# A change to a kernel

A Trainium2 kernel in Tile. Each change is traced through the code before it is run; then its result is given, and at the end why.

## The inputs

The reference program's inputs, by name, type and shape:

~~~text
L0_attn_X: float32 [4, 512, 512]
L0_attn_ln_w: float32 [512]
L0_attn_ln_b: float32 [512]
L0_attn_W_in: float32 [512, 1536]
L0_attn_W_out: float32 [512, 512]
L0_ffn_gate_w: float32 [512, 64]
L0_ffn_bias: float32 [64]
L0_ffn_w_gate: float32 [64, 512, 192]
L0_ffn_w_up: float32 [64, 512, 192]
L0_ffn_w_down: float32 [64, 192, 512]
L0_ffn_ws_gate: float32 [512, 192]
L0_ffn_ws_up: float32 [512, 192]
L0_ffn_ws_down: float32 [192, 512]
~~~

## The kernel

This version passes the check below. Parts that the changes do not touch are left out, as marked.

~~~python
import math
from contextlib import ExitStack
import concourse.bass as bass
import concourse.tile as tile
from concourse import mybir
from concourse.masks import make_identity
from concourse._compat import with_exitstack
F32 = mybir.dt.float32
BF = mybir.dt.bfloat16
U32 = mybir.dt.uint32
AF = mybir.ActivationFunctionType
ALU = mybir.AluOpType
AX = mybir.AxisListType
P = 128
B, S, D = 4, 512, 512
T = B * S
NT = T // P
TPB = S // P
DC = D // P
H, DH = 16, 32
ROT = DH // 2
E, K, F = 64, 6, 192
G, KG = 8, 4
EG = E // G
FH = F // 2
# ... lines 26 to 32 stand in the diff
                   w_gate, w_up, w_down, ws_gate, ws_up, ws_down, rope, out):
    nc = tc.nc
    X = X.flatten_outer_dims()
    out = out.flatten_outer_dims()
    const = ctx.enter_context(tc.tile_pool(name="const", bufs=1))
    wide = ctx.enter_context(tc.tile_pool(name="wide", bufs=1))
    small = ctx.enter_context(tc.tile_pool(name="small", bufs=4))
    psA = ctx.enter_context(tc.tile_pool(name="psA", bufs=2, space=bass.MemoryType.PSUM))
    psB = ctx.enter_context(tc.tile_pool(name="psB", bufs=2, space=bass.MemoryType.PSUM))
    psC = ctx.enter_context(tc.tile_pool(name="psC", bufs=1, space=bass.MemoryType.PSUM))
    psD = ctx.enter_context(tc.tile_pool(name="psD", bufs=3, space=bass.MemoryType.PSUM))
    dram = ctx.enter_context(tc.tile_pool(name="dram", bufs=1, space=bass.MemoryType.DRAM))
    x = []
    for t in range(NT):
        xt = wide.tile([P, D], F32, tag=f"x{t}", name=f"x{t}")
        nc.sync.dma_start(xt, X[t * P:(t + 1) * P, :])
        x.append(xt)
    ident = const.tile([P, P], F32, name="ident")
    make_identity(nc, ident)
    ones = const.tile([P, P], BF, name="ones")
    nc.gpsimd.memset(ones, 1.0)
    before = const.tile([P, P], BF, name="before")
    nc.gpsimd.affine_select(out=before, in_=ones, compare_op=ALU.is_gt, fill=0.0, base=0,
                            pattern=[[1, P]], channel_multiplier=-1)
    ones8 = const.tile([P, G, G], F32, name="ones8")
    nc.gpsimd.memset(ones8, 1.0)
    lower = const.tile([P, G, G], F32, name="lower")
    nc.gpsimd.affine_select(out=lower, in_=ones8, compare_op=ALU.is_gt, fill=0.0, base=0,
                            pattern=[[1, G], [-1, G]], channel_multiplier=0)
# ... lines 62 to 82 stand in the diff
    wout = const.tile([P, DC, D], F32, name="wout")
    lnw_b = const.tile([P, D], F32, name="lnw_b")
    lnb_b = const.tile([P, D], F32, name="lnb_b")
    rope_sb = const.tile([P, TPB, 2 * ROT], F32, name="rope_sb")
    def norm_stats(rows):
        n = len(rows)
        st = small.tile([P, n, 6], F32, tag="st", name="st")
        mv = small.tile([P, n, 2], F32, tag="mv", name="mv")
        for i, r in enumerate(rows):
            nc.vector.bn_stats(st[:, i, :], r)
            nc.vector.bn_aggr(mv[:, i, :], st[:, i, :])
        v = small.tile([P, n], F32, tag="v", name="v")
        nc.vector.tensor_scalar(v, mv[:, :, 1], EPS, None, ALU.add)
        sd = small.tile([P, n], F32, tag="sd", name="sd")
        nc.scalar.activation(sd, v, AF.Sqrt)
        r0 = small.tile([P, n], F32, tag="r0", name="r0")
        nc.vector.reciprocal(r0, sd)
        c = small.tile([P, n], F32, tag="c", name="c")
        nc.vector.tensor_mul(c, v, r0)
        nc.vector.tensor_mul(c, c, r0)
        nc.vector.tensor_scalar(c, c, -0.5, 1.5, ALU.mult, ALU.add)
        rs = small.tile([P, n], F32, tag="rs", name="rs")
        nc.vector.tensor_mul(rs, r0, c)
        return mv, rs
    def normalize(dst, src, mv, rs, i):
        nc.vector.tensor_scalar(dst, src, mv[:, i, 0:1], rs[:, i:i + 1], ALU.subtract, ALU.mult)
    def transposed(dst, src, n, w, rows, pool, copy):
        ps = pool.tile([P, 512], F32, tag="ps", name="ps_t")
        view = ps[:w, :n * rows].rearrange("p (c r) -> p c r", c=n)
        for c in range(n):
            nc.tensor.transpose(view[:, c, :], src[:, c * w:(c + 1) * w], ident[:rows, :rows])
        copy(dst, view)
    def gated(gu, rows, pool):
        sg = pool.tile([P, F], F32, tag="sg", name="sg")
        nc.scalar.activation(sg[:rows], gu[:rows, 0:F], AF.Sigmoid)
        nc.vector.tensor_mul(sg[:rows], sg[:rows], gu[:rows, 0:F])
# ... lines 119 to 157 stand in the diff
                    transposed(hT, h, 2, FH, P, psB, nc.scalar.copy)
                    so = psD.tile([P, 512], F32, tag="ps", name="so")
                    for c in range(2):
# ... lines 161 to 322 stand in the diff
            ap = s.enter_context(tc.tile_pool(name="ap", bufs=4))
            for b in range(B):
                qT = qp.tile([P, DC, S], F32, tag="qT", name="qT")
                kT = qp.tile([P, DC, S], F32, tag="kT", name="kT")
                v = qp.tile([P, TPB, D], F32, tag="v", name="v")
                xs = [x[b * TPB + i] for i in range(TPB)]
                mv, rs = norm_stats(xs)
                ls = []
                for i in range(TPB):
                    l = qp.tile([P, D], F32, tag=f"l{i}", name=f"l{i}", bufs=1)
                    normalize(l, xs[i], mv, rs, i)
                    nc.gpsimd.tensor_add(xs[i], xs[i], l)
                    ls.append(l)
                mv, rs = norm_stats(ls)
                for i in range(TPB):
                    l = ls[i]
                    normalize(l, l, mv, rs, i)
                    nc.gpsimd.tensor_mul(l, l, lnw_b)
                    nc.gpsimd.tensor_add(l, l, lnb_b)
                    lT = ap.tile([P, DC, P], F32, tag="lT", name="lT")
                    transposed(lT, l, DC, P, P, psA, nc.scalar.copy)
                    cosb = rope_sb[:, i, 0:ROT].unsqueeze(1).to_broadcast([P, H, ROT])
                    sinb = rope_sb[:, i, ROT:2 * ROT]
                    for n in range(3):
                        pq = psD.tile([P, 512], F32, tag="ps", name="pq")
                        for c in range(DC):
                            nc.tensor.matmul(pq, lhsT=lT[:, c, :], rhs=win[:, c, n * D:(n + 1) * D],
                                             start=c == 0, stop=c == DC - 1)
                        if n == 2:
                            nc.scalar.copy(v[:, i, :], pq)
                            continue
                        pv = pq.rearrange("p (h d) -> p h d", h=H)
                        qk = ap.tile([P, H, DH], F32, tag="qk", name="qk")
                        rt = ap.tile([P, H, ROT], F32, tag="rt", name="rt")
                        nc.vector.tensor_tensor(qk[:, :, 0:ROT], pv[:, :, 0:ROT], cosb, ALU.mult)
                        for o in range(2):
                            nc.vector.tensor_tensor(
                                rt[:, :, o:ROT:2], pv[:, :, 1 - o:ROT:2],
                                sinb[:, o:ROT:2].unsqueeze(1).to_broadcast([P, H, ROT // 2]), ALU.mult)
                        nc.scalar.copy(qk[:, :, ROT:DH], pv[:, :, ROT:DH])
                        nc.vector.tensor_add(qk[:, :, 0:ROT], qk[:, :, 0:ROT], rt)
                        to = (qT, kT)[n][:, :, i * P:(i + 1) * P]
                        qkf = qk.rearrange("p h d -> p (h d)")
                        if n == 0:
                            transposed(to, qkf, DC, P, P, psA, lambda d, f: nc.scalar.activation(
                                d, f, AF.Copy, scale=1.0 / math.sqrt(DH)))
                        else:
                            transposed(to, qkf, DC, P, P, psA, nc.vector.tensor_copy)
                sums = [qp.tile([P, H], F32, tag=f"sums{q}", name=f"sums{q}") for q in range(TPB)]
                cx = {}
                def probs(q, h):
                    c, j = divmod(h, P // DH)
                    rows = slice(j * DH, (j + 1) * DH)
                    sc = psD.tile([P, 512], F32, tag="ps", name="sc")
                    nc.tensor.matmul(sc, lhsT=qT[rows, c, q * P:(q + 1) * P], rhs=kT[rows, c, :],
                                     start=True, stop=True)
                    nm = small.tile([P, 1], F32, tag="nm", name="nm")
                    nc.vector.tensor_reduce(nm, sc, AX.X, ALU.max, negate=True)
                    pr = ap.tile([P, S], F32, tag="p", name="p")
                    nc.scalar.activation(pr, sc, AF.Exp, bias=nm, accum_out=sums[q][:, h:h + 1])
                    return q, h, pr
                def turned(q, h, pr):
                    pT = ap.tile([P, TPB, P], F32, tag="pT", name="pT")
                    transposed(pT, pr, TPB, P, P, (psA, psB)[h % 2],
                               nc.vector.tensor_copy if h % 4 else nc.scalar.copy)
                    return q, h, pT
                def values(q, h, pT):
                    if h == 0:
                        cx[q] = psC.tile([P, 512], F32, tag="ps", name="cx")
                    for i in range(TPB):
                        nc.tensor.matmul(cx[q][:, h * DH:(h + 1) * DH], lhsT=pT[:, i, :],
                                         rhs=v[:, i, h * DH:(h + 1) * DH],
                                         start=i == 0, stop=i == TPB - 1)
                    if h == H - 1:
                        project(q)
                def project(q):
                    rc = small.tile([P, H], F32, tag="rc", name="rc")
                    nc.vector.reciprocal(rc, sums[q])
                    cs = ap.tile([P, H, DH], F32, tag="cs", name="cs")
                    nc.vector.tensor_tensor(cs, cx.pop(q).rearrange("p (h d) -> p h d", h=H),
                                            rc.unsqueeze(2).to_broadcast([P, H, DH]), ALU.mult)
                    cT = ap.tile([P, DC, P], F32, tag="cT", name="cT")
                    transposed(cT, cs.rearrange("p h d -> p (h d)"), DC, P, P, psD, nc.scalar.copy)
                    po = psD.tile([P, 512], F32, tag="ps", name="po")
                    for c in range(DC):
                        nc.tensor.matmul(po, lhsT=cT[:, c, :], rhs=wout[:, c, :],
                                         start=c == 0, stop=c == DC - 1)
                    nc.vector.tensor_add(xs[q], xs[q], po)
                heads = [(q, h) for q in range(TPB) for h in range(H)]
                pr, pt = {}, {}
                for n in range(len(heads) + 3):
                    if n < len(heads):
                        pr[n] = probs(*heads[n])
                    if 0 <= n - 2 < len(heads):
                        pt[n - 2] = turned(*pr.pop(n - 2))
                    if n >= 3:
                        values(*pt.pop(n - 3))
# ... lines 420 to 430 left out
def _rope_table():
# ... lines 432 to 434 left out
    ang = np.arange(S, dtype=f)[:, None] * inv[None, :]
    cos, sin = np.repeat(np.cos(ang), 2, axis=1), np.repeat(np.sin(ang), 2, axis=1)
    sin[:, 0::2] *= f(-1.0)
    return np.ascontiguousarray(np.concatenate([cos, sin], axis=1).astype(f))
def kernel(**inputs):
# ... lines 440 to 448 left out
    for name, a in given.items():
        arrays[f"in_{name}_dram"] = a
        args.append(nc.dram_tensor(f"in_{name}_dram", a.shape, _mybir.dt.from_np(a.dtype), kind="ExternalInput").ap())
    args.append(nc.dram_tensor("out_0_dram", (B, S, D), _mybir.dt.float32, kind="ExternalOutput").ap())
# ... lines 453 to 456 left out
~~~

## The check

Each version is built for the chip and then run in the instruction-level simulator with its race detector on. The run must end, and the outputs must be finite and agree with the reference within bounds. A version can fail by a data race, a semaphore race, a deadlock, NaN or inf, wrong values, a read of memory that it has not written, or a refusal by the build. The simulator fills memory that was never written with NaN and refuses most reads of bytes that still belong to an earlier tile. Tile gives a tile its slot at its first write; tiles of one tag take their slots in the order in which the code first writes them, while other ready work may be reordered; a deadlock over slots is found when the kernel is built.

## Change 1, to the kernel above

~~~diff
--- before.py
+++ after.py
@@ -26,7 +26,9 @@
 CAP = 96
 NEG = -3.0e38
 EPS = 1e-5
-FAR = 4096.0
+ENT = 16
+NOSLOT = 1.0e6
+AHEAD = 3
 W_SCALE = 0.5 * 2.5
 @with_exitstack
 def macaron_kernel(ctx: ExitStack, tc: tile.TileContext, X, ln_w, ln_b, W_in, W_out, gate_w, bias,
@@ -62,21 +64,18 @@
     iota_e = const.tile([P, E], F32, name="iota_e")
     nc.gpsimd.iota(iota_e, pattern=[[1, E]], base=0, channel_multiplier=0,
                    allow_small_or_imprecise_dtypes=True)
-    slots = const.tile([P, CAP], F32, name="slots")
-    nc.gpsimd.iota(slots, pattern=[[1, CAP]], base=-int(FAR), channel_multiplier=0,
-                   allow_small_or_imprecise_dtypes=True)
-    tid = const.tile([P, NT, 2], BF, name="tid")
-    nc.gpsimd.iota(tid[:, :, 0], pattern=[[0, NT]], base=0, channel_multiplier=1,
-                   allow_small_or_imprecise_dtypes=True)
-    nc.gpsimd.iota(tid[:, :, 1], pattern=[[1, NT]], base=0, channel_multiplier=0,
-                   allow_small_or_imprecise_dtypes=True)
+    empty = const.tile([CAP, ENT], F32, name="empty")
+    nc.gpsimd.memset(empty, 0.0)
+    nc.gpsimd.iota(empty[:, 0:1].bitcast(U32), pattern=[[0, 1]], base=T, channel_multiplier=1)
+    zero = const.tile([CAP, D], F32, name="zero")
+    nc.gpsimd.memset(zero, 0.0)
     gw = const.tile([P, DC, E], F32, name="gw")
-    nc.scalar.dma_start(gw, gate_w.rearrange("(c p) e -> p c e", p=P))
+    nc.scalar.dma_start(gw, gate_w.rearrange("(p c) e -> p c e", c=DC))
     bias_b = const.tile([P, E], F32, name="bias_b")
     nc.scalar.dma_start(bias_b, bias.partition_broadcast(P))
     wsgu = const.tile([P, DC, 2 * F], F32, name="wsgu")
-    nc.scalar.dma_start(wsgu[:, :, 0:F], ws_gate.rearrange("(c p) f -> p c f", p=P))
-    nc.scalar.dma_start(wsgu[:, :, F:2 * F], ws_up.rearrange("(c p) f -> p c f", p=P))
+    nc.scalar.dma_start(wsgu[:, :, 0:F], ws_gate.rearrange("(p c) f -> p c f", c=DC))
+    nc.scalar.dma_start(wsgu[:, :, F:2 * F], ws_up.rearrange("(p c) f -> p c f", c=DC))
     wsd = const.tile([FH, 2, D], F32, name="wsd")
     nc.scalar.dma_start(wsd, ws_down.rearrange("(c p) d -> p c d", p=FH))
     win = const.tile([P, DC, 3 * D], F32, name="win")
@@ -119,39 +118,152 @@
         h = pool.tile([P, F], F32, tag="h", name="h")
         nc.vector.tensor_mul(h[:rows], sg[:rows], gu[:rows, F:2 * F])
         return h
+    queue = [dram.tile([E * CAP, ENT], F32, tag=f"queue{i}", name=f"queue{i}") for i in range(2)]
+    xn_d = [dram.tile([T + CAP, D], F32, tag=f"xn_d{i}", name=f"xn_d{i}") for i in range(2)]
+    total = [dram.tile([T + CAP, D], F32, tag=f"total{i}", name=f"total{i}") for i in range(2)]
+    for i in range(2):
+        nc.scalar.dma_start(queue[i].rearrange("(e p) r -> p e r", p=CAP),
+                            empty.unsqueeze(1).to_broadcast([CAP, E, ENT]))
+        nc.scalar.dma_start(xn_d[i][T:T + CAP, :], zero)
+        nc.scalar.dma_start(total[i][T:T + CAP, :], zero)
+    SENT = mybir.DependencyInfo(mybir.DependencyClass.Sync, mybir.DependencyReason.DATA)
     def ffn(layer):
-        xn_d = dram.tile([T, D], F32, tag=f"xn_d{layer}", name=f"xn_d{layer}")
-        eo_d = dram.tile([E * CAP, D], F32, tag=f"eo_d{layer}", name=f"eo_d{layer}")
         with ExitStack() as s:
             keep = s.enter_context(tc.tile_pool(name=f"keep{layer}", bufs=1))
-            wp = s.enter_context(tc.tile_pool(name=f"wp{layer}", bufs=3))
+            rp = s.enter_context(tc.tile_pool(name=f"rp{layer}", bufs=2))
+            wp = s.enter_context(tc.tile_pool(name=f"wp{layer}", bufs=AHEAD + 1))
             ep = s.enter_context(tc.tile_pool(name=f"ep{layer}", bufs=2))
-            loaded = {}
+            loaded, rows, sent = {}, {}, []
             def load_expert(e):
-                wgu = wp.tile([P, DC, 2 * F], F32, tag="wgu", name="wgu")
-                nc.sync.dma_start(wgu[:, :, 0:F], w_gate[e].rearrange("(c p) f -> p c f", p=P))
-                nc.sync.dma_start(wgu[:, :, F:2 * F], w_up[e].rearrange("(c p) f -> p c f", p=P))
+                wgu = wp.tile([P, 2, DC, F], F32, tag="wgu", name="wgu")
+                nc.sync.dma_start(wgu[:, 0], w_gate[e].rearrange("(p c) f -> p c f", c=DC))
+                nc.sync.dma_start(wgu[:, 1], w_up[e].rearrange("(p c) f -> p c f", c=DC))
                 wd = wp.tile([FH, 2, D], F32, tag="wd", name="wd")
                 nc.sync.dma_start(wd, w_down[e].rearrange("(c p) d -> p c d", p=FH))
                 loaded[e] = (wgu, wd)
-            scores = keep.tile([P, NT, E], F32, name="scores")
-            for g in range(NT // TPB):
+            for e in range(AHEAD):
+                load_expert(e)
+            before_g = keep.tile([P, E], BF, name="before_g")
+            nc.vector.memset(before_g, 0.0)
+            def route(g):
+                ent = rp.tile([P, TPB, K, ENT], F32, tag="ent", name="ent")
+                nc.gpsimd.memset(ent, 0.0)
+                xTs = []
                 mv, rs = norm_stats([x[g * TPB + i] for i in range(TPB)])
+                lg = psD.tile([P, 512], F32, tag="ps", name="lg")
                 for i in range(TPB):
                     t = g * TPB + i
-                    xn = ep.tile([P, D], F32, tag="xn", name="xn")
-                    normalize(xn, x[t], mv, rs, i)
-                    nc.gpsimd.dma_start(xn_d[t * P:(t + 1) * P, :], xn)
-                    xT = ep.tile([P, DC, P], F32, tag="xT", name="xT")
+                    xn = rp.tile([P, D], F32, tag="xn", name="xn", bufs=3)
+                    normalize(xn.rearrange("p (c q) -> p q c", c=DC),
+                              x[t].rearrange("p (q c) -> p q c", c=DC), mv, rs, i)
+                    nc.sync.dma_start(xn_d[layer][t * P:(t + 1) * P, :], xn)
+                    xT = rp.tile([P, DC, P], F32, tag="xT", name="xT", bufs=6)
                     transposed(xT, xn, DC, P, P, psA, nc.scalar.copy)
-                    lg = psD.tile([P, 512], F32, tag="ps", name="lg")
+                    xTs.append(xT)
                     for c in range(DC):
-                        nc.tensor.matmul(lg[:, :E], lhsT=xT[:, c, :], rhs=gw[:, c, :],
+                        nc.tensor.matmul(lg[:, i * E:(i + 1) * E], lhsT=xT[:, c, :], rhs=gw[:, c, :],
                                          start=c == 0, stop=c == DC - 1)
-                    nc.scalar.activation(scores[:, t, :], lg[:, :E], AF.Sigmoid)
+                scores = rp.tile([P, TPB, E], F32, tag="scores", name="scores")
+                nc.scalar.activation(scores.rearrange("p t e -> p (t e)"), lg[:, :TPB * E], AF.Sigmoid)
+                sb = rp.tile([P, TPB, E], F32, tag="sb", name="sb")
+                nc.vector.tensor_tensor(sb, scores, bias_b.unsqueeze(1).to_broadcast([P, TPB, E]), ALU.add)
+                gs = sb.rearrange("p t (g e) -> p (t g) e", g=G)
+                m1 = rp.tile([P, TPB * G, 4], F32, tag="m1", name="m1")
+                m2 = rp.tile([P, TPB * G, 4], F32, tag="m2", name="m2")
+                mt = rp.tile([P, TPB * G, 2], F32, tag="mt", name="mt")
+                nc.vector.tensor_tensor(m1, gs[:, :, 0:4], gs[:, :, 4:8], ALU.max)
+                nc.vector.tensor_tensor(m2, gs[:, :, 0:4], gs[:, :, 4:8], ALU.min)
+                for w in (2, 1):
+                    nc.vector.tensor_tensor(mt[:, :, 0:w], m1[:, :, 0:w], m1[:, :, w:2 * w], ALU.min)
+                    nc.vector.tensor_tensor(m1[:, :, 0:w], m1[:, :, 0:w], m1[:, :, w:2 * w], ALU.max)
+                    nc.vector.tensor_tensor(m2[:, :, 0:w], m2[:, :, 0:w], m2[:, :, w:2 * w], ALU.max)
+                    nc.vector.tensor_tensor(m2[:, :, 0:w], m2[:, :, 0:w], mt[:, :, 0:w], ALU.max)
+                grp = rp.tile([P, TPB, G], F32, tag="grp", name="grp")
+                nc.vector.tensor_add(grp.rearrange("p t g -> p (t g)"), m1[:, :, 0], m2[:, :, 0])
+                other = grp.unsqueeze(2).to_broadcast([P, TPB, G, G])
+                own = grp.unsqueeze(3).to_broadcast([P, TPB, G, G])
+                gt = rp.tile([P, TPB, G, G], F32, tag="gt", name="gt")
+                eq = rp.tile([P, TPB, G, G], F32, tag="eq", name="eq")
+                nc.vector.tensor_tensor(gt, other, own, ALU.is_gt)
+                nc.vector.tensor_tensor(eq, other, own, ALU.is_equal)
+                eqv = eq.rearrange("p t g j -> p t (g j)")
+                nc.vector.tensor_tensor(
+                    eqv, eqv, lower.rearrange("p g j -> p (g j)").unsqueeze(1).to_broadcast([P, TPB, G * G]),
+                    ALU.mult)
+                nc.vector.tensor_add(gt, gt, eq)
+                rank = rp.tile([P, TPB, G], F32, tag="rank", name="rank")
+                nc.vector.tensor_reduce(rank, gt, AX.X, ALU.add)
+                inn = rp.tile([P, TPB * G], F32, tag="inn", name="inn")
+                off = rp.tile([P, TPB * G], F32, tag="off", name="off")
+                rankf = rank.rearrange("p t g -> p (t g)")
+                nc.vector.tensor_scalar(inn, rankf, float(KG), None, ALU.is_lt)
+                nc.vector.tensor_scalar(off, rankf, float(KG), NEG, ALU.is_ge, ALU.mult)
+                nc.vector.tensor_tensor(gs, gs, inn.unsqueeze(2).to_broadcast([P, TPB * G, EG]), ALU.mult)
+                nc.vector.tensor_tensor(gs, gs, off.unsqueeze(2).to_broadcast([P, TPB * G, EG]), ALU.add)
+                top = rp.tile([P, TPB, 8], F32, tag="top", name="top")
+                topi = rp.tile([P, TPB, 8], U32, tag="topi", name="topi")
+                for i in range(TPB):
+                    nc.vector.max(top[:, i, :], sb[:, i, :])
+                    nc.vector.max_index(topi[:, i, :], top[:, i, :], sb[:, i, :])
+                idf = rp.tile([P, K, TPB], F32, tag="idf", name="idf")
+                nc.vector.tensor_copy(idf, topi[:, :, 0:K].rearrange("p t k -> p k t"))
+                oh = rp.tile([P, K, TPB * E], BF, tag="oh", name="oh")
+                M = rp.tile([P, TPB, E], BF, tag="M", name="M")
+                for k in range(K):
+                    nc.vector.tensor_tensor(oh[:, k].rearrange("p (t e) -> p t e", t=TPB),
+                                            iota_e.unsqueeze(1).to_broadcast([P, TPB, E]),
+                                            idf[:, k, :].unsqueeze(2).to_broadcast([P, TPB, E]), ALU.is_equal)
+                Mf = M.rearrange("p t e -> p (t e)")
+                nc.vector.tensor_add(Mf, oh[:, 0], oh[:, 1])
+                for k in range(2, K):
+                    nc.vector.tensor_add(Mf, Mf, oh[:, k])
+                Ms = rp.tile([P, TPB, E], BF, tag="Ms", name="Ms")
+                nc.vector.tensor_copy(Ms[:, 0, :], before_g)
+                for i in range(1, TPB):
+                    nc.vector.tensor_add(Ms[:, i, :], Ms[:, i - 1, :], M[:, i - 1, :])
+                if g < NT // TPB - 1:
+                    nc.vector.tensor_add(before_g, Ms[:, TPB - 1, :], M[:, TPB - 1, :])
+                pp = psD.tile([P, 512], F32, tag="ps", name="pp")
+                nc.tensor.matmul(pp[:, :TPB * E], lhsT=before, rhs=Mf, start=True, stop=False)
+                nc.tensor.matmul(pp[:, :TPB * E], lhsT=ones, rhs=Ms.rearrange("p t e -> p (t e)"),
+                                 start=False, stop=True)
+                sk = rp.tile([P, TPB, K], F32, tag="sk", name="sk")
+                pk = rp.tile([P, TPB, K], F32, tag="pk", name="pk")
+                sf = scores.rearrange("p t e -> p (t e)")
+                for of, to in ((sf, sk), (pp[:, :TPB * E], pk)):
+                    pr = rp.tile([P, K, TPB * E], F32, tag="pr", name="pr", bufs=1)
+                    nc.vector.tensor_tensor(pr, oh, of.unsqueeze(1).to_broadcast([P, K, TPB * E]), ALU.mult)
+                    nc.vector.tensor_reduce(to.rearrange("p t k -> p k t"),
+                                            pr.rearrange("p k (t e) -> p k t e", t=TPB), AX.X, ALU.add)
+                den = rp.tile([P, TPB], F32, tag="den", name="den")
+                nc.vector.tensor_reduce(den, sk, AX.X, ALU.add)
+                nc.vector.reciprocal(den, den)
+                nc.vector.tensor_scalar(den, den, W_SCALE, None, ALU.mult)
+                nc.vector.tensor_tensor(ent[:, :, :, 1], sk, den.unsqueeze(2).to_broadcast([P, TPB, K]), ALU.mult)
+                for k in range(K):
+                    nc.gpsimd.iota(ent[:, :, k, 0].bitcast(U32), pattern=[[P, TPB]], base=g * S, channel_multiplier=1)
+                full = rp.tile([P, TPB, K], F32, tag="full", name="full")
+                nc.vector.tensor_scalar(full, pk, float(CAP), NOSLOT, ALU.is_ge, ALU.mult)
+                nc.vector.tensor_tensor(pk, pk, full, ALU.add)
+                slot = rp.tile([P, TPB, K], U32, tag="slot", name="slot")
+                nc.vector.scalar_tensor_tensor(slot, idf.rearrange("p k t -> p t k"), float(CAP), pk,
+                                               ALU.mult, ALU.add)
+                for i in range(TPB):
+                    for k in range(K):
+                        ins = nc.gpsimd.indirect_dma_start(
+                            out=queue[layer], in_=ent[:, i, k, :], in_offset=None,
+                            out_offset=bass.IndirectOffsetOnAxis(ap=slot[:, i, k:k + 1], axis=0),
+                            bounds_check=E * CAP - 1, oob_is_err=False).ins
+                        tc.declare_no_dep(ins, group=f"sent{layer}", reason="entries of their own")
+                        tc.add_to_no_dep_group(f"sent{layer}", ins)
+                        sent.append(ins)
+                return xTs
+            def shared(g, xTs):
+                for i in range(TPB):
+                    t = g * TPB + i
                     gu = psD.tile([P, 512], F32, tag="ps", name="gu_s")
                     for c in range(DC):
-                        nc.tensor.matmul(gu[:, :2 * F], lhsT=xT[:, c, :], rhs=wsgu[:, c, :],
+                        nc.tensor.matmul(gu[:, :2 * F], lhsT=xTs[i][:, c, :], rhs=wsgu[:, c, :],
                                          start=c == 0, stop=c == DC - 1)
                     h = gated(gu, P, ep)
                     hT = ep.tile([FH, 2, P], F32, tag="hT", name="hT_s")
@@ -161,162 +273,69 @@
                         nc.tensor.matmul(so, lhsT=hT[:, c, :], rhs=wsd[:, c, :],
                                          start=c == 0, stop=c == 1)
                     nc.vector.scalar_tensor_tensor(x[t], so, 0.5, x[t], ALU.mult, ALU.add)
-            for e in range(2):
-                load_expert(e)
-            sb = keep.tile([P, NT, E], F32, tag="w0", name="sb")
-            nc.vector.tensor_tensor(sb, scores, bias_b.unsqueeze(1).to_broadcast([P, NT, E]), ALU.add)
-            gs = sb.rearrange("p t (g e) -> p (t g) e", g=G)
-            m1 = keep.tile([P, NT * G, 4], F32, name="m1")
-            m2 = keep.tile([P, NT * G, 4], F32, name="m2")
-            mt = keep.tile([P, NT * G, 2], F32, name="mt")
-            nc.vector.tensor_tensor(m1, gs[:, :, 0:4], gs[:, :, 4:8], ALU.max)
-            nc.vector.tensor_tensor(m2, gs[:, :, 0:4], gs[:, :, 4:8], ALU.min)
-            for w in (2, 1):
-                nc.vector.tensor_tensor(mt[:, :, 0:w], m1[:, :, 0:w], m1[:, :, w:2 * w], ALU.min)
-                nc.vector.tensor_tensor(m1[:, :, 0:w], m1[:, :, 0:w], m1[:, :, w:2 * w], ALU.max)
-                nc.vector.tensor_tensor(m2[:, :, 0:w], m2[:, :, 0:w], m2[:, :, w:2 * w], ALU.max)
-                nc.vector.tensor_tensor(m2[:, :, 0:w], m2[:, :, 0:w], mt[:, :, 0:w], ALU.max)
-            grp = keep.tile([P, NT, G], F32, name="grp")
-            nc.vector.tensor_add(grp.rearrange("p t g -> p (t g)"), m1[:, :, 0], m2[:, :, 0])
-            other = grp.unsqueeze(2).to_broadcast([P, NT, G, G])
-            own = grp.unsqueeze(3).to_broadcast([P, NT, G, G])
-            gt = keep.tile([P, NT, G, G], F32, tag="w1", name="gt")
-            eq = keep.tile([P, NT, G, G], F32, tag="w2", name="eq")
-            nc.vector.tensor_tensor(gt, other, own, ALU.is_gt)
-            nc.vector.tensor_tensor(eq, other, own, ALU.is_equal)
-            eqv = eq.rearrange("p t g j -> p t (g j)")
-            nc.vector.tensor_tensor(
-                eqv, eqv, lower.rearrange("p g j -> p (g j)").unsqueeze(1).to_broadcast([P, NT, G * G]),
-                ALU.mult)
-            nc.vector.tensor_add(gt, gt, eq)
-            rank = keep.tile([P, NT, G], F32, name="rank")
-            nc.vector.tensor_reduce(rank, gt, AX.X, ALU.add)
-            inn = keep.tile([P, NT * G], F32, name="inn")
-            off = keep.tile([P, NT * G], F32, name="off")
-            rankf = rank.rearrange("p t g -> p (t g)")
-            nc.vector.tensor_scalar(inn, rankf, float(KG), None, ALU.is_lt)
-            nc.vector.tensor_scalar(off, rankf, float(KG), NEG, ALU.is_ge, ALU.mult)
-            nc.vector.tensor_tensor(gs, gs, inn.unsqueeze(2).to_broadcast([P, NT * G, EG]), ALU.mult)
-            nc.vector.tensor_tensor(gs, gs, off.unsqueeze(2).to_broadcast([P, NT * G, EG]), ALU.add)
-            top = keep.tile([P, NT, 8], F32, name="top")
-            topi = keep.tile([P, NT, 8], U32, name="topi")
-            for t in range(NT):
-                nc.vector.max(top[:, t, :], sb[:, t, :])
-                nc.vector.max_index(topi[:, t, :], top[:, t, :], sb[:, t, :])
-            idf = keep.tile([P, K, NT], F32, name="idf")
-            nc.vector.tensor_copy(idf, topi[:, :, 0:K].rearrange("p t k -> p k t"))
-            oh = keep.tile([P, K, NT, E], BF, name="oh")
-            M = keep.tile([P, NT, E], BF, name="M")
-            for k in range(K):
-                nc.vector.tensor_tensor(oh[:, k], iota_e.unsqueeze(1).to_broadcast([P, NT, E]),
-                                        idf[:, k, :].unsqueeze(2).to_broadcast([P, NT, E]), ALU.is_equal)
-                if k == 1:
-                    nc.vector.tensor_add(M, oh[:, 0], oh[:, 1])
-                elif k > 1:
-                    nc.vector.tensor_add(M, M, oh[:, k])
-            Ms = keep.tile([P, NT, E], BF, name="Ms")
-            nc.vector.memset(Ms[:, 0, :], 0.0)
-            for t in range(1, NT):
-                nc.vector.tensor_add(Ms[:, t, :], Ms[:, t - 1, :], M[:, t - 1, :])
-            pos = keep.tile([P, NT, E], F32, tag="w0", name="pos")
-            posm = keep.tile([P, NT, E], F32, tag="w1", name="posm")
-            for hf in range(2):
-                tt = slice(hf * NT // 2, (hf + 1) * NT // 2)
-                pp = psD.tile([P, 512], F32, tag="ps", name="pp")
-                nc.tensor.matmul(pp, lhsT=before, rhs=M[:, tt, :].rearrange("p t e -> p (t e)"),
-                                 start=True, stop=False)
-                nc.tensor.matmul(pp, lhsT=ones, rhs=Ms[:, tt, :].rearrange("p t e -> p (t e)"),
-                                 start=False, stop=True)
-                nc.scalar.copy(pos[:, tt, :].rearrange("p t e -> p (t e)"), pp)
-            nc.vector.scalar_tensor_tensor(posm, M, -FAR, pos, ALU.mult, ALU.add)
-            rowi = keep.tile([P, NT, K], U32, name="rowi")
-            wk = keep.tile([P, NT, K], F32, name="wk")
-            def combine_plan():
-                sk = keep.tile([P, NT, K], F32, name="sk")
-                pk = keep.tile([P, NT, K], F32, name="pk")
-                for k in range(K):
-                    for of, to in ((scores, sk), (pos, pk)):
-                        pr = keep.tile([P, NT, E], F32, tag="w2", name="pr")
-                        nc.vector.tensor_mul(pr, oh[:, k], of)
-                        nc.vector.tensor_reduce(to[:, :, k], pr, AX.X, ALU.add)
-                den = keep.tile([P, NT], F32, name="den")
-                nc.vector.tensor_reduce(den, sk, AX.X, ALU.add)
-                nc.vector.reciprocal(den, den)
-                nc.vector.tensor_scalar(den, den, W_SCALE, None, ALU.mult)
-                nc.vector.tensor_tensor(sk, sk, den.unsqueeze(2).to_broadcast([P, NT, K]), ALU.mult)
-                nc.vector.scalar_tensor_tensor(wk, pk, float(CAP), sk, ALU.is_lt, ALU.mult)
-                nc.vector.tensor_scalar(pk, pk, float(CAP - 1), None, ALU.min)
-                nc.vector.scalar_tensor_tensor(rowi, idf.rearrange("p k t -> p t k"), float(CAP), pk,
-                                               ALU.mult, ALU.add)
-            toki = keep.tile([CAP, E], U32, name="toki")
-            NG = 4
-            def queues(e0):
-                pi = psC.tile([P, 512], F32, tag="ps", name="pi")
-                for j in range(NG):
-                    sel = ep.tile([P, NT, CAP], BF, tag="sel", name="sel")
-                    nc.vector.tensor_tensor(sel, slots.unsqueeze(1).to_broadcast([P, NT, CAP]),
-                                            posm[:, :, e0 + j].unsqueeze(2).to_broadcast([P, NT, CAP]),
-                                            ALU.is_equal)
-                    for t in range(NT):
-                        nc.tensor.matmul(pi[:CAP, 2 * j:2 * j + 2], lhsT=sel[:, t, :], rhs=tid[:, t, :],
-                                         start=t == 0, stop=t == NT - 1)
-                pf = ep.tile([CAP, NG, 2], F32, tag="pf", name="pf")
-                nc.vector.tensor_copy(pf, pi[:CAP, :2 * NG].rearrange("p (j two) -> p j two", two=2))
-                nc.vector.scalar_tensor_tensor(toki[:, e0:e0 + NG], pf[:, :, 1], float(P), pf[:, :, 0],
-                                               ALU.mult, ALU.add)
-            bufs = {}
-            def gather(e):
-                buf = wp.tile([CAP, D], F32, tag="buf", name="buf")
+                    nc.scalar.dma_start(total[layer][t * P:(t + 1) * P, :], x[t])
+            for g in range(NT // TPB):
+                shared(g, route(g))
+            NQ = 8
+            entries = []
+            def load_entries(n):
+                en = keep.tile([CAP, NQ, ENT], F32, name=f"en{n}")
+                ins = nc.sync.dma_start(en, queue[layer].rearrange("(e p) r -> p e r", p=CAP)[:, n * NQ:(n + 1) * NQ, :])
+                for to in sent:
+                    tc.add_manual_dep(ins.ins, to.name, SENT, reason="all entries are in place")
+                entries.append(en)
+            def load_rows(e):
+                xr = wp.tile([CAP, D], F32, tag="xr", name="xr", bufs=4)
+                en = entries[e // NQ]
                 nc.gpsimd.indirect_dma_start(
-                    out=buf, out_offset=None, in_=xn_d,
-                    in_offset=bass.IndirectOffsetOnAxis(ap=toki[:, e:e + 1], axis=0))
-                bufs[e] = buf
+                    out=xr, out_offset=None, in_=xn_d[layer],
+                    in_offset=bass.IndirectOffsetOnAxis(ap=en[:, e % NQ, 0:1].bitcast(U32), axis=0))
+                rows[e] = xr
             def expert_in(e):
                 wgu, wd = loaded[e]
                 bT = ep.tile([P, DC, CAP], F32, tag="bT", name="bT")
-                transposed(bT, bufs.pop(e), DC, P, CAP, psA, nc.vector.tensor_copy)
+                transposed(bT, rows.pop(e), DC, P, CAP, psA, nc.vector.tensor_copy)
                 gu = psD.tile([P, 512], F32, tag="ps", name="gu")
                 for c in range(DC):
-                    nc.tensor.matmul(gu[:CAP, :2 * F], lhsT=bT[:, c, :], rhs=wgu[:, c, :],
+                    nc.tensor.matmul(gu[:CAP, :2 * F].rearrange("p (w f) -> p w f", w=2),
+                                     lhsT=bT[:, c, :], rhs=wgu[:, :, c, :],
                                      start=c == 0, stop=c == DC - 1)
                 return gated(gu, CAP, ep)
             def expert_out(e, h):
                 wgu, wd = loaded.pop(e)
+                en = entries[e // NQ][:, e % NQ, :]
                 hT = ep.tile([FH, 2, CAP], F32, tag="hT", name="hT")
                 transposed(hT, h[:CAP], 2, FH, CAP, psB, nc.scalar.copy)
                 eo = psD.tile([P, 512], F32, tag="ps", name="eo")
                 for c in range(2):
                     nc.tensor.matmul(eo[:CAP], lhsT=hT[:, c, :], rhs=wd[:, c, :],
                                      start=c == 0, stop=c == 1)
-                ob = wp.tile([CAP, D], F32, tag="ob", name="ob")
-                nc.scalar.copy(ob, eo[:CAP])
-                nc.scalar.dma_start(eo_d[e * CAP:(e + 1) * CAP, :], ob)
-            queues(0)
-            for e in range(2):
-                gather(e)
+                ob = wp.tile([CAP, D], F32, tag="ob", name="ob", bufs=4)
+                nc.scalar.activation(ob, eo[:CAP], AF.Copy, scale=en[:, 1:2])
+                nc.gpsimd.indirect_dma_start(
+                    out=total[layer], in_=ob, in_offset=None,
+                    out_offset=bass.IndirectOffsetOnAxis(ap=en[:, 0:1].bitcast(U32), axis=0),
+                    compute_op=ALU.add)
+            for n in range(E // NQ):
+                load_entries(n)
+            load_rows(0)
+            load_rows(1)
             last = None
             for e in range(E):
-                if e % NG == 0 and e + NG < E:
-                    queues(e + NG)
+                if e + AHEAD < E:
+                    load_expert(e + AHEAD)
                 if e + 2 < E:
-                    load_expert(e + 2)
-                    gather(e + 2)
+                    load_rows(e + 2)
                 h = expert_in(e)
                 if last is not None:
                     expert_out(*last)
                 last = (e, h)
-                if e == NG:
-                    combine_plan()
             expert_out(*last)
             for t in range(NT):
-                for k in range(K):
-                    row = wp.tile([P, D], F32, tag="row", name="row", bufs=8)
-                    nc.gpsimd.indirect_dma_start(
-                        out=row, out_offset=None, in_=eo_d,
-                        in_offset=bass.IndirectOffsetOnAxis(ap=rowi[:, t, k:k + 1], axis=0))
-                    nc.vector.scalar_tensor_tensor(x[t], row, wk[:, t, k:k + 1], x[t], ALU.mult, ALU.add)
-                if layer == 1:
-                    nc.sync.dma_start(out[t * P:(t + 1) * P, :], x[t])
+                if layer == 0:
+                    nc.sync.dma_start(x[t], total[layer][t * P:(t + 1) * P, :])
+                else:
+                    nc.sync.dma_start(out[t * P:(t + 1) * P, :], total[layer][t * P:(t + 1) * P, :])
     def attention():
         with ExitStack() as s:
             qp = s.enter_context(tc.tile_pool(name="qp", bufs=2))
~~~

### Trace

1. Hunks in order.
 - Constants: `FAR` goes; `ENT`, `NOSLOT` and `AHEAD` come in.
 - Const pool: `slots` and `tid` go; `empty` [96,16] and `zero` [96,512] come. `gw`, `wsgu` and the expert weights switch to `(p c)`.
 - New DRAM tiles, two each: `queue`, `xn_d`, `total`, initialised from the scalar queue.
 - `ffn`: pool `rp` is added, `wp` has 4 buffers, and routing runs per group of four row tiles. `lg` holds four score groups in one bank. 96 indirect scatters per layer write `queue`.
 - Expert part: `load_entries`, `load_rows`, a scaled copy into `ob`, an accumulating scatter into `total`, and a final load or store from `total`.

2. Does anything still use the removed names? `FAR`, `slots`, `tid`, `posm`, `toki`, `eo_d`, `rowi` and `wk` appear only in removed lines. `AHEAD` and `ENT` are module constants, and `transposed` and `gated` take their own `rows` parameter, so the new dict `rows` does not disturb them.

3. Does the feature permutation agree everywhere? `normalize` writes `xn[c*128+q]` from `x[4q+c]`. The transpose of slice c puts feature 4q+c on partition q. `gw`, `wsgu` and `wgu`, viewed as `(p c)`, put row 4p+c at [p,c]. For q=5, c=2 both sides name feature 22. `xn_d` stores the permuted row, so `bT` has the same order. `rhs=wgu[:, :, c, :]` is [128,2,192] against an output view of [96,2,192], 384 columns, inside one bank. The two down projections keep their old view on both sides.

4. Do four accumulation groups in `lg` harm one another? Group i writes columns 64i to 64i+63, with start at c=0. By the Trainium skill's PSUM page, a start clears the bits of the whole bank but not the data. Group 0 has its fourth matmul before group 1 starts, as the code writes them, and matmuls start and complete in order. Groups are not interleaved, so cleared bits of a finished group are harmless. The sigmoid then reads 256 written columns. `pp` uses start on the first and no start on the second matmul over the same 256 columns, which adds correctly.

5. Positions by hand. At g=0, `before_g` is zero, Ms[0]=0 and Ms[3]=M[0]+M[1]+M[2]; `before_g` becomes the sum of all four. At g=2 it holds eight tiles, and at g=3 twelve; the update is skipped there. Per-partition counts stay at 15 or less, exact in bf16. `before` counts earlier partitions in the same tile and `ones` counts all earlier tiles, so pk is the token's unique position in its expert.

6. Slots. For e=63, pk=95 the slot is 6143, equal to the bound. For pk=96, NOSLOT lifts it to about one million, exact in fp32, beyond `bounds_check=E * CAP - 1`, and `oob_is_err=False` skips it. Could two tokens hit one row in one DMA? The same k with different experts gives different blocks; the same expert gives different positions. Unique. Normalisation still uses all six scores in `den`, as `wk` did.

7. Entries. Column 0 as U32 is `g*512 + i*128 + p`, which is the token number: g=3, i=3, p=127 gives 2047. Column 1 is the weight. The memset of `ent` writes the other columns, so the 64-byte rows are fully written. Unused queue rows come from `empty`: 2048+p and weight 0. Rows 2048 to 2143 exist in `xn_d` and `total` and are filled from `zero`. Gathers therefore read written memory, and an empty row yields zero rather than NaN.

8. Who orders the scatters into `queue`? Members of group `sent{layer}` are declared free of one another. Initialisation must precede them. Even if history kept only the first scatter as last writer, that scatter's wait on the initialisation covers the rest if it stands in the GpSimd stream ahead of them, since a DMA's semaphore wait happens on the issuing sequencer. Among themselves they write distinct rows by step 6.

9. Who orders the entry loads behind all 96 scatters? Automatic tracking might see only some, but `for to in sent: tc.add_manual_dep(ins.ins, to.name, SENT, ...)` names each with a Sync class. `from` is the load and `to` a scatter; `sent` already holds `.ins` objects, so the attributes match. The builder's internals for `declare_no_dep` are not printed.

10. Accumulation into `total`. The DMA page warns that another access between an accumulate's read and write loses data. No no-dep group is declared here, and each accumulate names the whole tile, so Tile orders each behind the previous. Earlier writers are `total[layer][t...] <- x[t]` and the zero rows, also tracked. Within one DMA, real tokens are distinct for an expert and the fillers are 2048+p with distinct p, so no index repeats. Accumulate is issued from GpSimd, which that page requires.

11. Slot deadlock? At iteration e, `load_expert(e+3)` wants the slot of e-1 among four, while `expert_out(e-1)` comes later in the code. That output needs `wd` of e-1, `h`, `hT`, a PSUM slot and `ob`; none depends on the waiting load. At e=1, expert 4 waits for expert 0, whose weights are present. At e=60 the last load, 63, waits for 59. `xr` has four buffers for at most three live tiles. `xT` has six for four live tiles per group. In `route`, `lg` is read before `pp` is needed; `psD` has three buffers. `ent` for g=2 waits on scatters of g=0 already issued. `pr` has one buffer, and its reduce precedes the second write.

12. Space, since much is added. Const: 512 + 5·256 + 64 + 2048 + 1024 + 256 + 6144 + 4096 + 24576 + 8192 + 4096 + 512 = 52800. x: 32768. small: about 1536. rp: ent 3072, xn 6144, xT 12288, scores and sb 4096, m1/m2/mt 2560, gt/eq 4096, oh 6144, pr 6144, M/Ms 2048, remainder about 2500: about 49100. wp: 24576+16384+8192+8192 = 57344. ep: 2048+1536+1536+3072 = 8192. keep: 128+4096 = 4224. The sum is about 205960 against about 212990, roughly 7 KB free. Attention's pools are unchanged and sum below this.

13. Operand legality. `tensor_tensor(pr, oh, pp...)` has one PSUM input. GpSimd touches only SBUF. `en[:, 1:2]` is a [96,1] fp32 scale pointer, which ScalarE accepts. Bitcasts keep 4 bytes. Reductions write fp32. The entry load has 768 short runs, far under the descriptor limit.

14. The end. Layer 0 reloads `x[t]` from `total` after the last accumulate; rows carry x plus half the shared output plus the weighted experts, the same sum as before. Layer 1 copies `total` to `out`, DRAM to DRAM.

15. Weighing. No certain fault was found. The riskiest access is the entry load from `queue` after mutually unordered scatters, closed by the `add_manual_dep` loop. Remaining doubt lies with the no-dep declarations under the race detector and with the space margin. The forecast is a pass.

Verdict before the run: it passes the check (chance of passing: 77 in 100).

### Result

The version passed the check.

## Why change 1 passed

A near version produced NaN or inf:

~~~text
NonfiniteError: queue0_144 has 18432 nan elements, 36.36363636363637%
~~~

From that version to this one (the hunks that bear on the fault; 6 others are left out):

~~~diff
--- before.py
+++ after.py
@@ -27,6 +27,5 @@
 NEG = -3.0e38
 EPS = 1e-5
-ROW = D + 16
-IDX, SLOT, WT = D, D + 1, D + 1 + K
+ENT = 16
 NOSLOT = 1.0e6
 AHEAD = 3
@@ -66,10 +65,9 @@
     nc.gpsimd.iota(iota_e, pattern=[[1, E]], base=0, channel_multiplier=0,
                    allow_small_or_imprecise_dtypes=True)
-    sid = const.tile([CAP, E], F32, name="sid")
-    nc.gpsimd.iota(sid, pattern=[[CAP, E]], base=0, channel_multiplier=1,
-                   allow_small_or_imprecise_dtypes=True)
-    empty = const.tile([CAP, 16], F32, name="empty")
-    nc.gpsimd.memset(empty, -1.0)
+    empty = const.tile([CAP, ENT], F32, name="empty")
+    nc.gpsimd.memset(empty, 0.0)
     nc.gpsimd.iota(empty[:, 0:1].bitcast(U32), pattern=[[0, 1]], base=T, channel_multiplier=1)
+    zero = const.tile([CAP, D], F32, name="zero")
+    nc.gpsimd.memset(zero, 0.0)
     gw = const.tile([P, DC, E], F32, name="gw")
     nc.scalar.dma_start(gw, gate_w.rearrange("(p c) e -> p c e", c=DC))
@@ -121,9 +119,13 @@
         nc.vector.tensor_mul(h[:rows], sg[:rows], gu[:rows, F:2 * F])
         return h
-    queue = [dram.tile([E * CAP, ROW], F32, tag=f"queue{i}", name=f"queue{i}") for i in range(2)]
+    queue = [dram.tile([E * CAP, ENT], F32, tag=f"queue{i}", name=f"queue{i}") for i in range(2)]
+    xn_d = [dram.tile([T + CAP, D], F32, tag=f"xn_d{i}", name=f"xn_d{i}") for i in range(2)]
     total = [dram.tile([T + CAP, D], F32, tag=f"total{i}", name=f"total{i}") for i in range(2)]
     for i in range(2):
-        nc.sync.dma_start(queue[i].rearrange("(e p) r -> p e r", p=CAP)[:, :, D:ROW],
-                          empty.unsqueeze(1).to_broadcast([CAP, E, 16]))
+        nc.scalar.dma_start(queue[i].rearrange("(e p) r -> p e r", p=CAP),
+                            empty.unsqueeze(1).to_broadcast([CAP, E, ENT]))
+        nc.scalar.dma_start(xn_d[i][T:T + CAP, :], zero)
+        nc.scalar.dma_start(total[i][T:T + CAP, :], zero)
+    SENT = mybir.DependencyInfo(mybir.DependencyClass.Sync, mybir.DependencyReason.DATA)
     def ffn(layer):
         with ExitStack() as s:
@@ -272,21 +277,23 @@
             for g in range(NT // TPB):
                 shared(g, route(g))
-            zero = keep.tile([CAP, D], F32, name="zero")
-            nc.gpsimd.memset(zero, 0.0)
-            nc.scalar.dma_start(total[layer][T:T + CAP, :], zero)
+            NQ = 8
+            entries = []
+            def load_entries(n):
+                en = keep.tile([CAP, NQ, ENT], F32, name=f"en{n}")
+                ins = nc.sync.dma_start(en, queue[layer].rearrange("(e p) r -> p e r", p=CAP)[:, n * NQ:(n + 1) * NQ, :])
+                for to in sent:
+                    tc.add_manual_dep(ins.ins, to.name, SENT, reason="all entries are in place")
+                entries.append(en)
             def load_rows(e):
-                xr = wp.tile([CAP, ROW], F32, tag="xr", name="xr", bufs=4)
-                nc.sync.dma_start(xr, queue[layer][e * CAP:(e + 1) * CAP, :])
+                xr = wp.tile([CAP, D], F32, tag="xr", name="xr", bufs=4)
+                en = entries[e // NQ]
+                nc.gpsimd.indirect_dma_start(
+                    out=xr, out_offset=None, in_=xn_d[layer],
+                    in_offset=bass.IndirectOffsetOnAxis(ap=en[:, e % NQ, 0:1].bitcast(U32), axis=0))
                 rows[e] = xr
             def expert_in(e):
                 wgu, wd = loaded[e]
-                xr = rows[e]
-                ws = ep.tile([CAP, K], F32, tag="ws", name="ws", bufs=4)
-                we = ep.tile([CAP, 1], F32, tag="we", name="we", bufs=4)
-                nc.vector.scalar_tensor_tensor(ws, xr[:, SLOT:SLOT + K], sid[:, e:e + 1], xr[:, WT:WT + K],
-                                               ALU.is_equal, ALU.mult)
-                nc.vector.tensor_reduce(we, ws, AX.X, ALU.add)
                 bT = ep.tile([P, DC, CAP], F32, tag="bT", name="bT")
-                transposed(bT, xr[:, 0:D], DC, P, CAP, psA, nc.vector.tensor_copy)
+                transposed(bT, rows.pop(e), DC, P, CAP, psA, nc.vector.tensor_copy)
                 gu = psD.tile([P, 512], F32, tag="ps", name="gu")
                 for c in range(DC):
~~~

The riskiest place is a capacity slot that no token takes. Such a row is still transposed, multiplied and accumulated, and a weight of 0 does not turn NaN into 0. Here the whole 16-column entry is initialised by `empty.unsqueeze(1).to_broadcast([CAP, E, ENT])`. Its index is 2048+p, and `xn_d[i][T:T + CAP, :]` and `total[i][T:T + CAP, :]` are both filled from `zero`, so gather and accumulate stay on written, finite rows.

The near version kept the activations in the queue row, with `ROW = D + 16` = 528 columns, but initialised only `[:, :, D:ROW]`. Its `load_rows` read `queue[layer][e * CAP:(e + 1) * CAP, :]`, which is 96 × 528 = 50688 elements. The message's 18432 is 36.3636% of that, and 18432 = 36 × 512: 36 slots without a token, each missing exactly its D columns. The message names only `queue0_144`; the counts tie it to that load, while which expert it was is not printed.

The deciding rule comes from the stated check: memory never written is filled with NaN. The code shows which bytes were left unwritten.

The trace in hindsight. The forecast was right. Step 7 decided it: "Unused queue rows come from `empty`", with rows 2048 to 2143 "filled from `zero`". Recounted: 63·96+95 = 6143, 3·512+3·128+127 = 2047, 96 scatters per layer, and about 205960 bytes of SBUF against about 212,800. Steps 8 and 9 rest on unprinted builder behaviour, `declare_no_dep` and `add_manual_dep`; step 9 says so, step 8 does not. The pass settles, for the build and the race detector, the two doubts left in step 15: the no-dep group and the space margin. On a chip both orderings are not run.

To carry over. When fixed-capacity expert slots are read in full, check that every column of an unused slot, and every row its filler index points to, is written with finite data before the first read; a zero weight does not cancel NaN.
